# A change to a kernel

A Trainium2 kernel in Tile for eight cores. Each change is traced through the code before it is run; then its result is given, and at the end why.

## The inputs

The reference program's inputs, by name, type and shape, before any split over the cores:

~~~text
x: bfloat16 [1, 384, 384, 128]
L0_conv_norm_g: bfloat16 [128]
L0_conv_norm_b: bfloat16 [128]
L0_conv_Wl: bfloat16 [128, 128]
L0_conv_bl: bfloat16 [128]
L0_conv_Wlg: bfloat16 [128, 128]
L0_conv_blg: bfloat16 [128]
L0_conv_Wr: bfloat16 [128, 128]
L0_conv_br: bfloat16 [128]
L0_conv_Wrg: bfloat16 [128, 128]
L0_conv_brg: bfloat16 [128]
L0_conv_onorm_g: bfloat16 [128]
L0_conv_onorm_b: bfloat16 [128]
L0_conv_Wout: bfloat16 [128, 128]
L0_conv_bout: bfloat16 [128]
L0_conv_Wg: bfloat16 [128, 128]
L0_conv_bg: bfloat16 [128]
L1_conv_W_left: bfloat16 [128, 128]
L1_conv_b_left: bfloat16 [128]
L1_conv_W_right: bfloat16 [128, 128]
L1_conv_b_right: bfloat16 [128]
L1_conv_W_gate: bfloat16 [128, 128]
L1_conv_b_gate: bfloat16 [128]
L1_conv_W_eq: bfloat16 [128, 128]
L1_conv_b_eq: bfloat16 [128]
L1_conv_W_out: bfloat16 [128, 128]
L1_conv_b_out: bfloat16 [128]
L1_conv_ln_scale: bfloat16 [128]
L1_conv_ln_bias: bfloat16 [128]
~~~

## The kernel

This version passes the check below.

~~~python
import contextlib
from concourse import mybir
from concourse.kernels.custom_comms.operand import get_peer_info
from concourse.libnrt import PhysicalAddress, logical_to_physical_core_id
from concourse.masks import make_identity
BF = mybir.dt.bfloat16
F32 = mybir.dt.float32
I32 = mybir.dt.int32
ALU = mybir.AluOpType
ACT = mybir.ActivationFunctionType
GROUPS = [list(range(8))]
ENG = mybir.EngineType
ORDERED = {ENG.PE, ENG.Activation, ENG.DVE}
N = 384
C = 128
ROWS = 48
NB = 4
RB = 12
EPS = 1e-5
MAGIC = 0x5F3759DF
NZ = 6
def input_shard_spec():
    return {"x": (None, ("core_a", "core_b", "hbm"), None, None)}
def _pa(arm, rank):
    logical = arm.logical - arm.logical % 8 + rank
    return PhysicalAddress.from_phys(logical_to_physical_core_id(logical, arm.node_id_4), node_id=arm.node_id_4)
def _variance(E, pool, st, v, n, tag):
    d = pool.tile([128, n], F32, tag=tag + "d", name=tag + "d")
    m = pool.tile([128, n], F32, tag=tag + "m", name=tag + "m")
    return [
        lambda: E.tensor_tensor(d, st[:, :, 1], st[:, :, 4], ALU.subtract),
        lambda: E.scalar_tensor_tensor(m, st[:, :, 2], EPS * C, st[:, :, 5], ALU.add, ALU.add),
        lambda: E.scalar_tensor_tensor(d, d, 0.25, d, ALU.mult, ALU.mult),
        lambda: E.scalar_tensor_tensor(v, m, 1.0 / C, d, ALU.mult, ALU.add),
    ]
def _rsqrt(E, pool, v, rstd, n, tag):
    i = pool.tile([128, n], I32, tag=tag + "i", name=tag + "i")
    y = pool.tile([128, n], F32, tag=tag + "y", name=tag + "y")
    t = pool.tile([128, n], F32, tag=tag + "t", name=tag + "t")
    def newton(out):
        return [
            lambda: E.tensor_tensor(t, y, y, ALU.mult),
            lambda: E.scalar_tensor_tensor(t, t, -0.5, v, ALU.mult, ALU.mult),
            lambda: E.scalar_tensor_tensor(out, t, 1.5, y, ALU.add, ALU.mult),
        ]
    return [
        lambda: E.tensor_scalar(i, v.bitcast(I32), 1, None, ALU.logical_shift_right),
        lambda: E.tensor_scalar(y.bitcast(I32), i, -1, MAGIC, ALU.mult, ALU.add),
    ] + newton(y) + newton(rstd)
def _moments(E, pool, st, nm, rstd, n, tag):
    v = pool.tile([128, n], F32, tag=tag + "v", name=tag + "v")
    steps = _variance(E, pool, st, v, n, tag)
    return steps[:1] + [lambda: E.tensor_tensor(nm, st[:, :, 1], st[:, :, 4], ALU.add)] + steps[1:] + [
        lambda: E.tensor_scalar(nm, nm, -0.5, None, ALU.mult)] + _rsqrt(E, pool, v, rstd, n, tag)
def _weave(main, chain):
    main, chain = list(main), list(chain)
    n, done = len(main), 0
    for k, one in enumerate(main):
        one()
        upto = -(-len(chain) * (k + 1) // n)
        for step in chain[done:upto]:
            step()
        done = upto
    for step in chain[done:]:
        step()
def kernel(tc, ins, outs):
    nc = tc.nc
    x, out = ins["x"], outs[0]
    V, S, G, T = nc.vector, nc.scalar, nc.gpsimd, nc.tensor
    NP = ROWS // 2
    with contextlib.ExitStack() as es, contextlib.ExitStack() as es_p1:
        const = es.enter_context(tc.sbuf_pool(name="const", bufs=1))
        big = es.enter_context(tc.sbuf_pool(name="big", bufs=1))
        lrp = es.enter_context(tc.sbuf_pool(name="lrp", bufs=1))
        LB = 8 * 48 * RB * 2
        L = [lrp.tile([128, 8, 3, 16, RB], BF, name=f"L{b}", offset=b * LB) for b in range(NB)]
        Rr = big.tile([128, 48, 3, 8, NB, 4], BF, name="Rr")
        sx = const.tile([128, ROWS], F32, name="sx")
        p1 = es_p1.enter_context(tc.sbuf_pool(name="p1", bufs=2, reuse_waits="tile"))
        X = [p1.tile([128, 4, 3, 128], BF, name=f"X{k}", bufs=1) for k in range(ROWS // 4)]
        def xrow(r):
            return X[r // 4][:, r % 4]
        def load_x(k):
            nc.sync.dma_start(out=X[k].rearrange("p r s c -> p r (s c)"),
                              in_=x[0, 4 * k:4 * k + 4].rearrange("r (p s) c -> p r (s c)", s=3))
        load_x(0)
        ident = const.tile([128, 128], BF, name="ident")
        make_identity(nc, ident)
        ones = const.tile([128, 1], BF, name="ones")
        V.memset(ones, 1.0)
        Wcat = const.tile([128, 512], BF, name="Wcat")
        Wout = const.tile([128, 128], BF, name="Wout")
        Wg = const.tile([128, 128], BF, name="Wg")
        Wle = const.tile([128, 128], BF, name="Wle")
        Wgate = const.tile([128, 128], BF, name="Wgate")
        WrF = const.tile([128, 128], F32, name="WrF")
        WoC = const.tile([128, 128], BF, name="WoC")
        CC = const.tile([128, 128], BF, name="CC")
        lnsb = const.tile([128, 2, 128], BF, name="lnsb")
        vec = const.tile([128, 16], F32, name="vec")
        bo, bgx, ble, bgt, b384, bout1 = (vec[:, k:k + 1] for k in range(6))
        warm = const.tile([128, 1], BF, name="warm")
        S.activation(warm, ones, ACT.Sigmoid)
        groups = [(0, 2), (2, 4), (4, 8)] + [(8, 12)] + [(a, a + 6) for a in range(12, ROWS, 6)]
        gst = {}
        def group_of(r):
            return next(k for k, (a, e) in enumerate(groups) if a <= r < e)
        def stats_rows(rows):
            main, chain = [], []
            for r in rows:
                g = group_of(r)
                r0, r1 = groups[g]
                if g not in gst:
                    gst[g] = [p1.tile([128, 18] + k, F32, name=nme, bufs=4)
                              for nme, k in (("st", [6]), ("nm", []), ("rstd", []))]
                st, nm, rstd = gst[g]
                for s in range(3):
                    main.append(lambda o=st[:, (r - r0) * 3 + s], i=xrow(r)[:, s]: V.bn_stats(o, i))
                if r == r1 - 1:
                    nt = 3 * (r1 - r0)
                    chain += _moments(V, p1, st[:, 0:nt], nm[:, 0:nt], rstd[:, 0:nt], nt, f"a{nt}_")
            return main, chain
        for rows in (range(0, 2), range(2, 4)):
            main, chain = stats_rows(rows)
            if rows[0] == 0:
                _weave(main, [])
                first = chain
            else:
                _weave(main, first)
                first = chain
        with tc.sbuf_pool(name="prep", bufs=1) as pp, tc.psum_pool(name="prepp", bufs=1) as pps:
            vrow = pp.tile([2, 128], BF, name="vrow")
            raw = pp.tile([128, 4, 128], BF, name="raw")
            brow = pp.tile([1, 4, 128], BF, name="brow")
            for k, nme in enumerate(("norm_g", "norm_b")):
                nc.scalar.dma_start(out=vrow[k:k + 1, :], in_=ins["L0_conv_" + nme][None, :])
            for k, nme in enumerate(("Wl", "Wr", "Wlg", "Wrg")):
                (nc.sync if k % 2 else nc.scalar).dma_start(out=raw[:, k], in_=ins["L0_conv_" + nme][:, :])
            for k, nme in enumerate(("bl", "br", "blg", "brg")):
                (nc.sync if k % 2 else nc.scalar).dma_start(out=brow[:, k], in_=ins["L0_conv_" + nme][None, :])
            vps = pps.tile([128, 2], BF, name="vps")
            T.transpose(vps, vrow, ident[0:2, 0:2])
            vc = pp.tile([128, 2], F32, name="vc")
            V.tensor_copy(vc, vps)
            A0 = pp.tile([128, 128], BF, name="A0")
            G.affine_select(out=A0, in_=ident, pattern=[[0, 128]], compare_op=ALU.is_gt,
                            fill=-1.0, base=127, channel_multiplier=-1)
            M = pp.tile([128, 128], BF, name="M")
            V.tensor_scalar(M, A0, vc[:, 0:1], None, ALU.mult)
            V.tensor_copy(M[:, 127:128], vc[:, 1:2])
            e127 = pp.tile([1, 128], BF, name="e127")
            V.memset(e127, 0.0)
            V.memset(e127[:, 127:128], 1.0)
            wps = pps.tile([128, 512], F32, name="wps")
            T.matmul(wps, M, raw.rearrange("c g h -> c (g h)"), start=True, stop=False)
            T.matmul(wps, e127, brow.rearrange("c g h -> c (g h)"), start=False, stop=True)
            V.tensor_copy(Wcat, wps)
        for k in range(1, ROWS // 4):
            load_x(k)
        late = _late_loads(nc, p1, ins)
        with tc.psum_pool(name="ps1", bufs=2, reuse_waits="tile") as ps1:
            zbuf = [p1.tile([128, 6, 128], BF, name=f"z{k}", bufs=1) for k in range(NZ)]
            for zb in zbuf:
                G.memset(zb[:, :, 127:128], 1.0)
            last = {}
            def normalise(t):
                r = 2 * t
                g = group_of(r)
                st, nm, rstd = gst[g]
                z = zbuf[t % NZ]
                for k in range(6):
                    rr = r + k // 3
                    i = (rr - groups[g][0]) * 3 + k % 3
                    eng = V if t == 0 and k % 2 else G
                    inst = eng.tensor_scalar(z[:, k, 0:127], xrow(rr)[:, k % 3, 0:127],
                                             nm[:, i:i + 1], rstd[:, i:i + 1], ALU.add, ALU.mult)
                last[G] = inst
            zTs = {}
            def transpose(t):
                r = 2 * t
                z = zbuf[t % NZ]
                zfull = ps1.tile([128, 8, 128], BF, name="zps")
                zps = zfull[:, 0:6]
                sxp = zfull[:, 6:8].rearrange("p a b -> p (a b)").bitcast(F32)
                for k in range(6):
                    T.transpose(zps[:, k], z[:, k], ident)
                for k in range(6):
                    T.matmul(sxp[:, k // 3:k // 3 + 1], xrow(r + k // 3)[:, k % 3], ones,
                             start=(k % 3 == 0), stop=(k % 3 == 2))
                zTs[t] = p1.tile([128, 6, 128], BF, name="zT")
                S.copy(zTs[t], zps)
                S.copy(sx[:, r:r + 2], sxp[:, 0:2])
            def project(t, LRs):
                r = 2 * t
                todo = []
                def gated(o, a, g):
                    last[V] = V.tensor_tensor(o, a, g, ALU.mult)
                zT = zTs[t]
                for q in range(2):
                    rr = r + q
                    pos = (rr % RB % 3) * 4 + rr % RB // 3
                    pr = ps1.tile([128, 3, 512], F32, name="pr")
                    for k in range(3):
                        T.matmul(pr[:, k], zT[:, 3 * q + k], Wcat, start=True, stop=True)
                    sg = p1.tile([128, 3, 256], BF, name="sg")
                    last[S] = S.activation(sg, pr[:, :, 256:512], ACT.Sigmoid)
                    lin = pr[:, :, 0:256]
                    if q:
                        lin = p1.tile([128, 3, 256], BF, name="lin")
                        S.copy(lin, pr[:, :, 0:256])
                    todo.append(lambda o=LRs[:, :, :, :, :, pos].rearrange("p l d s h -> p s (l d) h"),
                                a=lin.rearrange("p s (m h) -> p s m h", h=16),
                                g=sg.rearrange("p s (m h) -> p s m h", h=16): gated(o, a, g))
                return todo
            def exchange(b, LRs):
                Rt = p1.tile([128, 8, 3, 16, RB], BF, name="Rt")
                with tc.collective(replica_groups=GROUPS, shared_outs=[Rt, L[b]], sems=2) as cc:
                    inc = [cc.remote_dma_broadcast_einops(
                        dst.rearrange("p e s h r -> p e (s h r)"),
                        LRs[:, k].rearrange("p e s h r -> p e (s h r)"),
                        remote_sem=cc.sems[k], rearrange="R p S f -> S p R f")
                        for k, dst in ((1, Rt), (0, L[b]))]
                    cc.wait_inc(cc.sems[1], inc[0], acquire=[Rt])
                    cc.wait_inc(cc.sems[0], inc[1], acquire=[L[b]])
                return Rt
            def reorder(b, Rt, late):
                for sp, E in enumerate((G, V, S)):
                    with tc.issue_after(last[E].ins) if late else contextlib.nullcontext():
                        (E.copy if E is S else E.tensor_copy)(
                            Rr[:, :, sp, :, b, :],
                            Rt[:, :, :, :, sp * 4:sp * 4 + 4].rearrange("p e s h u -> p (s h) e u"))
            LRs, Rts = {}, {}
            ahead, chain = 4, first
            with tc.manual_schedule(engines=ORDERED):
                normalise(0)
                for t in range(-2, NP):
                    if t >= 0 and t % 6 == 0:
                        LRs[t // 6] = p1.tile([128, 2, 8, 3, 16, RB], BF, name="LRs")
                    upto = min(ROWS, ahead + (4 if t < 0 else 2))
                    main, chain_next = stats_rows(range(ahead, upto))
                    ahead = upto
                    if t >= 0:
                        main += project(t, LRs[t // 6])
                    if 0 <= t + 1 < NP:
                        transpose(t + 1)
                    _weave(main, chain)
                    chain = chain_next
                    if 0 < t + 2 < NP:
                        normalise(t + 2)
                    if t >= 6 and t % 6 == 1:
                        Rts[t // 6 - 1] = exchange(t // 6 - 1, LRs[t // 6 - 1])
                    if t >= 6 and t % 6 == 5:
                        reorder(t // 6 - 1, Rts[t // 6 - 1], True)
                Rts[NB - 1] = exchange(NB - 1, LRs[NB - 1])
                _late_weights(nc, p1, ps1, late, ident, Wout, Wg, Wle, Wgate, WrF, WoC, CC, lnsb,
                              bo, bgx, ble, bgt, b384, bout1)
                reorder(NB - 1, Rts[NB - 1], False)
        es_p1.close()
        with tc.sbuf_pool(name="p2", bufs=2, reuse_waits="tile") as p2, \
                tc.psum_pool(name="ps2", bufs=1, reuse_waits="tile") as ps2:
            crs, css, stats, xrs, subs = {}, {}, {}, {}, {}
            P = [{} for _ in range(ROWS // 2)]
            def bank2():
                return ps2.tile([128, 2, 512], F32, name="mm", bufs=3)
            def einsum_group(b, i):
                if i == 0:
                    css[b] = p2.tile([128, 8, RB, 3, 16], BF, name="cs", bufs=1)
                sp, half = i // 2, i % 2
                ep = bank2()
                for hl in range(8):
                    h = half * 8 + hl
                    for s in range(3):
                        T.matmul(ep[:, hl // 4, hl % 4 * 96:hl % 4 * 96 + 96],
                                 Rr[:, s * 16 + h, sp].rearrange("p e b u -> p (e b u)"),
                                 L[b][:, :, s, h, :], start=(s == 0), stop=(s == 2))
                for c in range(2):
                    dst = css[b][:, :, :, sp, half * 8 + c * 4:half * 8 + c * 4 + 4].rearrange("p d r l -> p (d r) l")
                    src = ep[:, c, 0:384].rearrange("p (l f) -> p f l", l=4)
                    (V.tensor_copy if (b == 0 and c) else S.copy)(dst, src)
            def core_exchange(b):
                cs = css[b]
                cr = p2.tile([128, 8, RB, 3, 16], BF, name="cr", bufs=3)
                with tc.collective(replica_groups=GROUPS, shared_outs=[cr], sems=1) as cc:
                    inc = cc.remote_dma_broadcast_einops(
                        cr.rearrange("p d r s h -> p d (r s h)"),
                        cs.rearrange("p d r s h -> p d (r s h)"),
                        remote_sem=cc.sems[0], rearrange="R p S f -> S p R f")
                    cc.wait_inc(cc.sems[0], inc, acquire=[cr])
                crs[b] = cr
                stats[b] = (p2.tile([128, RB * 3, 6], F32, name="st2"),
                            p2.tile([128, RB * 3], F32, name="nm2"),
                            p2.tile([128, RB * 3], F32, name="rstd2"))
            dve, chains = [], []
            def core_stats(b, lo, hi):
                st, nm, rstd = stats[b]
                main = [lambda t=t: V.bn_stats(st[:, t], crs[b][:, :, t // 3, t % 3, :]) for t in range(lo, hi)]
                return main
            def core_moments(b, lo, hi):
                st, nm, rstd = stats[b]
                return _moments(V, p2, st[:, lo:hi], nm[:, lo:hi], rstd[:, lo:hi], hi - lo, "b")
            def where(t):
                k = t // 2
                return k // 3, k % 3, t % 2
            def load(k):
                b, sub = k // 3, k % 3
                xrs[k] = p2.tile([128, 4, 3, 128], BF, name="xr", bufs=3)
                i0 = RB * b + sub
                nc.sync.dma_start(out=xrs[k].rearrange("p r s c -> p r (s c)"),
                                  in_=x[0, i0:i0 + 10:3].rearrange("r (p s) c -> p r (s c)", s=3))
            def mm(W, rhs):
                ps = bank2()
                for q in range(2):
                    T.matmul(ps[:, q, 0:N], W, rhs[:, q], start=True, stop=True)
                return ps
            def stage_a(t):
                b, sub, rp = where(t)
                d = P[t]
                xps = ps2.tile([128, 2, 3, 128], BF, name="tp", bufs=2)
                for q in range(2):
                    for s in range(3):
                        T.transpose(xps[:, q, s], xrs[t // 2][:, rp * 2 + q, s], ident)
                d["xT"] = xT = p2.tile([128, 2, N], BF, name="xT", bufs=6)
                S.activation(xT, xps.rearrange("h q s p -> h q (s p)"), ACT.Identity, bias=bout1)
            def stage_g0(t):
                d = P[t]
                gp = mm(Wg, d["xT"])
                d["g"] = p2.tile([128, 2, N], BF, name="g_", bufs=5)
                S.activation(d["g"], gp[:, :, 0:N], ACT.Sigmoid, bias=bgx)
            def stage_n(t):
                b, sub, rp = where(t)
                st, nm, rstd = stats[b]
                P[t]["n"] = n_ = p2.tile([128, 2, 3, 128], BF, name="n_", bufs=3)
                for q in range(2):
                    pos = sub * 4 + rp * 2 + q
                    for s in range(3):
                        i = pos * 3 + s
                        G.tensor_scalar(n_[:, q, s].rearrange("p (e h) -> p e h", e=8), crs[b][:, :, pos, s, :],
                                        nm[:, i:i + 1], rstd[:, i:i + 1], ALU.add, ALU.mult)
            def stage_b(t):
                n_ = P[t]["n"]
                nps = ps2.tile([128, 2, 3, 128], BF, name="tp", bufs=2)
                for q in range(2):
                    for s in range(3):
                        T.transpose(nps[:, q, s], n_[:, q, s], ident)
                P[t]["nT"] = p2.tile([128, 2, N], BF, name="nT")
                S.copy(P[t]["nT"], nps.rearrange("h q s p -> h q (s p)"))
            def stage_c(t):
                d = P[t]
                zo = mm(Wout, d["nT"])
                d["sz"] = p2.tile([128, 2], F32, name="sz", bufs=3)
                d["zg"] = p2.tile([128, 2, N], BF, name="zg", bufs=7)
                for q in range(2):
                    dve.append(lambda q=q: V.scalar_tensor_tensor(
                        d["zg"][:, q], zo[:, q, 0:N], bo, d["g"][:, q], ALU.add, ALU.mult,
                        accum_out=d["sz"][:, q:q + 1]))
                d["x1"] = p2.tile([128, 2, N], BF, name="x1", bufs=7)
                dve.append(lambda: V.tensor_tensor(d["x1"], d["zg"], d["xT"], ALU.add))
            def stage_d(t):
                d = P[t]
                gt = mm(Wgate, d["x1"])
                gs = p2.tile([128, 2, N], BF, name="gs")
                S.activation(gs, gt[:, :, 0:N], ACT.Sigmoid, bias=bgt)
                le = mm(Wle, d["x1"])
                rsp = le[:, 1, N:N + 2]
                b, sub, rp = where(t)
                i0 = b * RB + sub + rp * 6
                T.matmul(rsp, WrF, sx[:, i0:i0 + 4:3], start=True, stop=False)
                T.matmul(rsp, WrF, d["sz"], start=False, stop=True)
                d["y"] = y = d["zg"]
                rs = p2.tile([128, 2], F32, name="rs")
                d["Wi"] = p2.tile([128, 2, 128], BF, name="Wi", bufs=5)
                dve.append(lambda: V.tensor_scalar(rs, rsp, b384, None, ALU.add))
                dve.append(lambda: V.scalar_tensor_tensor(y, le[:, :, 0:N], ble, gs, ALU.add, ALU.mult))
                for q in range(2):
                    dve.append(lambda q=q: V.tensor_scalar(d["Wi"][:, q], WoC, rs[:, q:q + 1], None, ALU.mult))
            def finals(t):
                d = P[t]
                fin = bank2()
                for q in range(2):
                    for s in range(3):
                        f = fin[:, q, s * 128:s * 128 + 128]
                        T.matmul(f, d["y"][:, q, s * 128:s * 128 + 128], d["Wi"][:, q], start=True, stop=False)
                        T.matmul(f, d["x1"][:, q, s * 128:s * 128 + 128], CC, start=False, stop=True)
                return fin
            def stage_e(t):
                k, rp = t // 2, t % 2
                if rp == 0:
                    subs[k] = (p2.tile([128, 6, 6], F32, name="st3"), p2.tile([128, 6], F32, name="sq"))
                st, sq = subs[k]
                fin = finals(t)
                for i in range(6):
                    f = fin[:, i // 3, i % 3 * 128:i % 3 * 128 + 128]
                    if rp == 0:
                        dve.append(lambda i=i, f=f: V.bn_stats(st[:, i], f))
                    else:
                        junk = p2.tile([128, 128], BF, name="junk")
                        S.activation(junk, f, ACT.Square, accum_out=sq[:, i:i + 1])
            def stage_f(k):
                st, sq = subs[k]
                v = p2.tile([128, 2, 6], F32, name="v3")
                rs3 = p2.tile([128, 12], F32, name="rs3")
                subs[k] = (rs3, p2.tile([128, 12, 128], BF, name="o", bufs=3))
                chains.extend(_variance(V, p2, st, v[:, 0], 6, "f"))
                chains.append(lambda: V.tensor_scalar(v[:, 1], sq, 1.0 / C, EPS, ALU.mult, ALU.add))
                chains.extend(_rsqrt(V, p2, v.rearrange("p a b -> p (a b)"), rs3, 12, "f"))
            def stage_g(t):
                rs3, o = subs[t // 2]
                rp = t % 2
                fin = finals(t)
                o = o[:, rp * 6:rp * 6 + 6]
                for q in range(2):
                    for s in range(3):
                        S.activation(o[:, q * 3 + s], fin[:, q, s * 128:s * 128 + 128], ACT.Copy,
                                     scale=rs3[:, rp * 6 + q * 3 + s:rp * 6 + q * 3 + s + 1])
                G.tensor_tensor(o, o, lnsb[:, 0:1].to_broadcast([128, 6, 128]), ALU.mult)
                G.tensor_tensor(o, o, lnsb[:, 1:2].to_broadcast([128, 6, 128]), ALU.add)
            def send(k):
                o = subs[k][1].rearrange("p (r s) c -> p r (s c)", s=3)
                b, sub = k // 3, k % 3
                if k % 2:
                    land = lrp.tile([128, 7, 4, N], BF, name=f"land{k}", offset=0)
                else:
                    land = p2.tile([128, 7, 4, N], BF, name="land", bufs=1)
                def rows(r):
                    i0 = ROWS * r + RB * b + sub
                    return out[0, i0:i0 + 10:3].rearrange("u (p s) c -> p u (s c)", s=3)
                with tc.collective(replica_groups=GROUPS, shared_outs=[land], sems=1, stream="land",
                                   alternate_barrier_sems=True) as cc:
                    for arm in tc.SwitchCoreId([mybir.EngineType.Pool, mybir.EngineType.SP], n=128):
                        me = arm.logical % 8
                        if me == 0:
                            cc.wait_entry_barrier(synchronizes=[land])
                            total = sum(bin(get_peer_info(_pa(arm, r), arm.pa).peer_dma_mask).count("1")
                                        for r in range(1, 8))
                            cc.wait_inc(cc.sems[0], total, acquire=[land])
                            nc.sync.dma_start(out=rows(0), in_=o)
                            for r in range(1, 8):
                                nc.sync.dma_start(out=rows(r), in_=land[:, r - 1])
                        else:
                            peer = get_peer_info(arm.pa, _pa(arm, 0))
                            cc.remote_dma(land[:, me - 1], o, remote_sem=cc.sems[0],
                                          pid=peer.peer_pid, routing_id=peer.peer_routing_id,
                                          dma_engine_mask=peer.peer_dma_mask)
            LEAD = 4
            load(0)
            load(1)
            load(2)
            with tc.manual_schedule(engines=ORDERED):
                for i in range(6):
                    einsum_group(0, i)
                core_exchange(0)
                stage_a(0)
                for t in range(LEAD):
                    stage_a(t + 1) if t + 1 < LEAD else None
                    stage_g0(t) if t + 1 < LEAD else None
                for i in range(6):
                    einsum_group(1, i)
                core_exchange(1)
                _weave(core_stats(0, 0, 12), [])
                _weave(core_stats(0, 12, 36), core_moments(0, 0, 12))
                _weave([], core_moments(0, 12, 36))
                stage_n(0)
                for t in range(NP + 8):
                    nb, i = t // 6 + 1, t % 6
                    if nb < NB and i:
                        lo, hi = ((0, 0), (0, 9), (9, 18), (18, 27), (27, 36), (36, 36))[i]
                        dve.extend(core_stats(nb, lo, hi))
                        if i == 5:
                            chains.extend(core_moments(nb, 0, 36))
                    if 1 <= t < NP + 1:
                        stage_c(t - 1)
                    if 3 <= t < NP + 3:
                        stage_d(t - 3)
                    if t < NP:
                        stage_b(t)
                    if t + LEAD - 1 < NP:
                        stage_g0(t + LEAD - 1)
                    if t + LEAD < NP:
                        stage_a(t + LEAD)
                        if t % 2 == 1 and (t + LEAD) // 2 + 1 < 12:
                            load((t + LEAD) // 2 + 1)
                    if 7 <= t < NP + 7:
                        stage_g(t - 7)
                    if 4 <= t < NP + 4:
                        stage_e(t - 4)
                    if t >= 6 and t % 2 == 0 and t // 2 - 3 < 12:
                        stage_f(t // 2 - 3)
                    if t < 6:
                        einsum_group(2 + t // 3, t % 3 * 2)
                        einsum_group(2 + t // 3, t % 3 * 2 + 1)
                    _weave(dve, chains)
                    dve.clear()
                    chains.clear()
                    if t + 1 < NP:
                        stage_n(t + 1)
                    if t == 3:
                        core_exchange(2)
                    if t == 6:
                        core_exchange(3)
                    if t >= 9 and t % 2 == 1:
                        send((t - 9) // 2)
def _late_loads(nc, pp, ins):
    cols = ("L0_conv_onorm_g", "L0_conv_onorm_b", "L0_conv_bout", "L0_conv_bg", "L1_conv_b_left",
            "L1_conv_b_right", "L1_conv_b_gate", "L1_conv_b_eq", "L1_conv_b_out")
    vrow = pp.tile([9, 128], BF, name="vrow2", bufs=1)
    for k, nme in enumerate(cols):
        nc.sync.dma_start(out=vrow[k:k + 1, :], in_=ins[nme][None, :])
    w5 = pp.tile([128, 7, 128], BF, name="w5", bufs=1)
    for k, nme in enumerate(("L0_conv_Wout", "L0_conv_Wg", "L1_conv_W_left", "L1_conv_W_eq",
                             "L1_conv_W_gate", "L1_conv_W_out", "L1_conv_W_right")):
        nc.sync.dma_start(out=w5[:, k], in_=ins[nme][:, :])
    lnrow = pp.tile([1, 2, 128], BF, name="lnrow", bufs=1)
    nc.sync.dma_start(out=lnrow[:, 0], in_=ins["L1_conv_ln_scale"][None, :])
    nc.sync.dma_start(out=lnrow[:, 1], in_=ins["L1_conv_ln_bias"][None, :])
    return vrow, w5, lnrow
def _late_weights(nc, pp, pps, late, ident, Wout, Wg, Wle, Wgate, WrF, WoC, CC, lnsb,
                  bo, bgx, ble, bgt, b384, bout1):
    V, T = nc.vector, nc.tensor
    vrow, w5, lnrow = late
    psb = pps.tile([128, 8, 128], BF, name="zps").rearrange("p a b -> p (a b)")
    ps = psb.bitcast(F32)
    T.transpose(psb[:, 0:9], vrow, ident[0:9, 0:9])
    vb = pp.tile([128, 9], BF, name="vb")
    V.tensor_copy(vb, psb[:, 0:9])
    vc = pp.tile([128, 9], F32, name="vc2")
    V.tensor_copy(vc, vb)
    og, ob, bout0, bg0, bl1, br1, bgate1, beq1, bo1 = (vc[:, k:k + 1] for k in range(9))
    onesr = pp.tile([1, 128], BF, name="onesr")
    V.memset(onesr, 1.0)
    T.matmul(ps[:, 256:512], onesr, lnrow.rearrange("a b c -> a (b c)"), start=True, stop=True)
    V.tensor_copy(lnsb, ps[:, 256:512].rearrange("p (b c) -> p b c", b=2))
    V.tensor_scalar(Wout, w5[:, 0], og, None, ALU.mult)
    V.tensor_copy(Wg, w5[:, 1])
    V.tensor_tensor(Wle, w5[:, 2], w5[:, 3], ALU.add)
    V.tensor_copy(Wgate, w5[:, 4])
    V.tensor_copy(WrF, w5[:, 6])
    for k, (W, j) in enumerate(((w5[:, 0], 1), (Wg, 8), (Wle, 8), (Wgate, 8))):
        T.matmul(ps[:, 64 + k:65 + k], W, vb[:, j:j + 1], start=True, stop=True)
    V.tensor_tensor(bo, ps[:, 64:65], bout0, ALU.add)
    V.tensor_tensor(bgx, bg0, ps[:, 65:66], ALU.subtract)
    V.tensor_tensor(ble, bl1, beq1, ALU.add)
    V.tensor_tensor(ble, ble, ps[:, 66:67], ALU.subtract)
    V.tensor_tensor(bgt, bgate1, ps[:, 67:68], ALU.subtract)
    V.tensor_scalar(b384, br1, float(N), None, ALU.mult)
    V.tensor_copy(bout1, bo1)
    V.tensor_scalar(CC, ident, -1.0 / C, None, ALU.add)
    woT = pp.tile([128, 128], BF, name="woT")
    T.transpose(psb[:, 0:128], w5[:, 5], ident)
    V.tensor_copy(woT, psb[:, 0:128])
    T.matmul(ps[:, 128:256], woT, CC, start=True, stop=True)
    V.tensor_copy(WoC, ps[:, 128:256])
~~~

## The check

Each version is built for the chip and then run in the instruction-level simulator with its race detector on. The run must end, and the outputs must be finite and agree with the reference within bounds. A version can fail by a data race, a semaphore race, a deadlock, NaN or inf, wrong values, a read of memory that it has not written, or a refusal by the build. The simulator fills memory that was never written with NaN and refuses most reads of bytes that still belong to an earlier tile. Tile gives a tile its slot at its first write; tiles of one tag take their slots in the order in which the code first writes them, while other ready work may be reordered; a deadlock over slots is found when the kernel is built.

## Change 1, to the kernel above

~~~diff
--- before.py
+++ after.py
@@ -10,7 +10,7 @@
 ACT = mybir.ActivationFunctionType
 GROUPS = [list(range(8))]
 ENG = mybir.EngineType
-ORDERED = {ENG.PE, ENG.Activation, ENG.DVE}
+ORDERED = {ENG.PE, ENG.Activation, ENG.DVE, ENG.Pool}
 N = 384
 C = 128
 ROWS = 48
@@ -63,6 +63,12 @@
         done = upto
     for step in chain[done:]:
         step()
+class _Opened:
+    def __init__(self, manager):
+        self.manager = manager
+        self.cc = manager.__enter__()
+    def close(self):
+        self.manager.__exit__(None, None, None)
 def kernel(tc, ins, outs):
     nc = tc.nc
     x, out = ins["x"], outs[0]
@@ -162,7 +168,6 @@
             zbuf = [p1.tile([128, 6, 128], BF, name=f"z{k}", bufs=1) for k in range(NZ)]
             for zb in zbuf:
                 G.memset(zb[:, :, 127:128], 1.0)
-            last = {}
             def normalise(t):
                 r = 2 * t
                 g = group_of(r)
@@ -172,9 +177,8 @@
                     rr = r + k // 3
                     i = (rr - groups[g][0]) * 3 + k % 3
                     eng = V if t == 0 and k % 2 else G
-                    inst = eng.tensor_scalar(z[:, k, 0:127], xrow(rr)[:, k % 3, 0:127],
-                                             nm[:, i:i + 1], rstd[:, i:i + 1], ALU.add, ALU.mult)
-                last[G] = inst
+                    eng.tensor_scalar(z[:, k, 0:127], xrow(rr)[:, k % 3, 0:127],
+                                      nm[:, i:i + 1], rstd[:, i:i + 1], ALU.add, ALU.mult)
             zTs = {}
             def transpose(t):
                 r = 2 * t
@@ -191,44 +195,48 @@
                 S.copy(zTs[t], zps)
                 S.copy(sx[:, r:r + 2], sxp[:, 0:2])
             def project(t, LRs):
+                todo = []
                 r = 2 * t
-                todo = []
+                def place(rr):
+                    return (rr % RB % 3) * 4 + rr % RB // 3
                 def gated(o, a, g):
-                    last[V] = V.tensor_tensor(o, a, g, ALU.mult)
-                zT = zTs[t]
-                for q in range(2):
-                    rr = r + q
-                    pos = (rr % RB % 3) * 4 + rr % RB // 3
-                    pr = ps1.tile([128, 3, 512], F32, name="pr")
-                    for k in range(3):
-                        T.matmul(pr[:, k], zT[:, 3 * q + k], Wcat, start=True, stop=True)
-                    sg = p1.tile([128, 3, 256], BF, name="sg")
-                    last[S] = S.activation(sg, pr[:, :, 256:512], ACT.Sigmoid)
+                    V.tensor_tensor(o, a, g, ALU.mult)
+                swap = place(r) > place(r + 1)
+                p0, p1_ = sorted((place(r), place(r + 1)))
+                for s in range(3):
+                    pr = ps1.tile([128, 2, 512], F32, name="pr", bufs=3)
+                    for q in range(2):
+                        T.matmul(pr[:, q], zTs[t][:, 3 * (q ^ swap) + s], Wcat, start=True, stop=True)
+                    sg = p1.tile([128, 2, 256], BF, name="sg", bufs=4)
+                    S.activation(sg, pr[:, :, 256:512], ACT.Sigmoid)
                     lin = pr[:, :, 0:256]
-                    if q:
-                        lin = p1.tile([128, 3, 256], BF, name="lin")
+                    if s == 2 or (s == 1 and t % 2):
+                        lin = p1.tile([128, 2, 256], BF, name="lin", bufs=3)
                         S.copy(lin, pr[:, :, 0:256])
-                    todo.append(lambda o=LRs[:, :, :, :, :, pos].rearrange("p l d s h -> p s (l d) h"),
+                    todo.append(lambda o=LRs[:, :, :, s, :, p0:p1_ + 1:p1_ - p0].rearrange("p l d h r -> p r (l d) h"),
                                 a=lin.rearrange("p s (m h) -> p s m h", h=16),
                                 g=sg.rearrange("p s (m h) -> p s m h", h=16): gated(o, a, g))
                 return todo
-            def exchange(b, LRs):
+            def announce(b):
                 Rt = p1.tile([128, 8, 3, 16, RB], BF, name="Rt")
-                with tc.collective(replica_groups=GROUPS, shared_outs=[Rt, L[b]], sems=2) as cc:
-                    inc = [cc.remote_dma_broadcast_einops(
-                        dst.rearrange("p e s h r -> p e (s h r)"),
-                        LRs[:, k].rearrange("p e s h r -> p e (s h r)"),
-                        remote_sem=cc.sems[k], rearrange="R p S f -> S p R f")
-                        for k, dst in ((1, Rt), (0, L[b]))]
-                    cc.wait_inc(cc.sems[1], inc[0], acquire=[Rt])
-                    cc.wait_inc(cc.sems[0], inc[1], acquire=[L[b]])
+                return Rt, _Opened(tc.collective(replica_groups=GROUPS, shared_outs=[Rt, L[b]], sems=2))
+            def exchange(b, LRs, opened):
+                Rt, op = opened
+                cc = op.cc
+                inc = [cc.remote_dma_broadcast_einops(
+                    dst.rearrange("p e s h r -> p e (s h r)"),
+                    LRs[:, k].rearrange("p e s h r -> p e (s h r)"),
+                    remote_sem=cc.sems[k], rearrange="R p S f -> S p R f")
+                    for k, dst in ((1, Rt), (0, L[b]))]
+                cc.wait_inc(cc.sems[1], inc[0], acquire=[Rt])
+                cc.wait_inc(cc.sems[0], inc[1], acquire=[L[b]])
+                op.close()
                 return Rt
-            def reorder(b, Rt, late):
+            def reorder(b, Rt):
                 for sp, E in enumerate((G, V, S)):
-                    with tc.issue_after(last[E].ins) if late else contextlib.nullcontext():
-                        (E.copy if E is S else E.tensor_copy)(
-                            Rr[:, :, sp, :, b, :],
-                            Rt[:, :, :, :, sp * 4:sp * 4 + 4].rearrange("p e s h u -> p (s h) e u"))
+                    (E.copy if E is S else E.tensor_copy)(
+                        Rr[:, :, sp, :, b, :],
+                        Rt[:, :, :, :, sp * 4:sp * 4 + 4].rearrange("p e s h u -> p (s h) e u"))
             LRs, Rts = {}, {}
             ahead, chain = 4, first
             with tc.manual_schedule(engines=ORDERED):
@@ -236,7 +244,7 @@
                 for t in range(-2, NP):
                     if t >= 0 and t % 6 == 0:
                         LRs[t // 6] = p1.tile([128, 2, 8, 3, 16, RB], BF, name="LRs")
-                    upto = min(ROWS, ahead + (4 if t < 0 else 2))
+                    upto = min(ROWS, ahead + (4 if t < 1 else 2))
                     main, chain_next = stats_rows(range(ahead, upto))
                     ahead = upto
                     if t >= 0:
@@ -247,14 +255,16 @@
                     chain = chain_next
                     if 0 < t + 2 < NP:
                         normalise(t + 2)
-                    if t >= 6 and t % 6 == 1:
-                        Rts[t // 6 - 1] = exchange(t // 6 - 1, LRs[t // 6 - 1])
-                    if t >= 6 and t % 6 == 5:
-                        reorder(t // 6 - 1, Rts[t // 6 - 1], True)
-                Rts[NB - 1] = exchange(NB - 1, LRs[NB - 1])
+                    if t >= 0 and t % 6 == 3:
+                        opened = announce(t // 6)
+                    if t >= 6 and t % 6 == 0:
+                        Rts[t // 6 - 1] = exchange(t // 6 - 1, LRs[t // 6 - 1], opened)
+                    if t >= 6 and t % 6 == 4:
+                        reorder(t // 6 - 1, Rts[t // 6 - 1])
+                Rts[NB - 1] = exchange(NB - 1, LRs[NB - 1], opened)
                 _late_weights(nc, p1, ps1, late, ident, Wout, Wg, Wle, Wgate, WrF, WoC, CC, lnsb,
                               bo, bgx, ble, bgt, b384, bout1)
-                reorder(NB - 1, Rts[NB - 1], False)
+                reorder(NB - 1, Rts[NB - 1])
         es_p1.close()
         with tc.sbuf_pool(name="p2", bufs=2, reuse_waits="tile") as p2, \
                 tc.psum_pool(name="ps2", bufs=1, reuse_waits="tile") as ps2:
@@ -277,16 +287,17 @@
                     dst = css[b][:, :, :, sp, half * 8 + c * 4:half * 8 + c * 4 + 4].rearrange("p d r l -> p (d r) l")
                     src = ep[:, c, 0:384].rearrange("p (l f) -> p f l", l=4)
                     (V.tensor_copy if (b == 0 and c) else S.copy)(dst, src)
-            def core_exchange(b):
-                cs = css[b]
-                cr = p2.tile([128, 8, RB, 3, 16], BF, name="cr", bufs=3)
-                with tc.collective(replica_groups=GROUPS, shared_outs=[cr], sems=1) as cc:
-                    inc = cc.remote_dma_broadcast_einops(
-                        cr.rearrange("p d r s h -> p d (r s h)"),
-                        cs.rearrange("p d r s h -> p d (r s h)"),
-                        remote_sem=cc.sems[0], rearrange="R p S f -> S p R f")
-                    cc.wait_inc(cc.sems[0], inc, acquire=[cr])
-                crs[b] = cr
+            def core_announce(b):
+                crs[b] = p2.tile([128, 8, RB, 3, 16], BF, name="cr", bufs=3)
+                return _Opened(tc.collective(replica_groups=GROUPS, shared_outs=[crs[b]], sems=1))
+            def core_exchange(b, op):
+                cs, cr, cc = css[b], crs[b], op.cc
+                inc = cc.remote_dma_broadcast_einops(
+                    cr.rearrange("p d r s h -> p d (r s h)"),
+                    cs.rearrange("p d r s h -> p d (r s h)"),
+                    remote_sem=cc.sems[0], rearrange="R p S f -> S p R f")
+                cc.wait_inc(cc.sems[0], inc, acquire=[cr])
+                op.close()
                 stats[b] = (p2.tile([128, RB * 3, 6], F32, name="st2"),
                             p2.tile([128, RB * 3], F32, name="nm2"),
                             p2.tile([128, RB * 3], F32, name="rstd2"))
@@ -414,59 +425,68 @@
                                      scale=rs3[:, rp * 6 + q * 3 + s:rp * 6 + q * 3 + s + 1])
                 G.tensor_tensor(o, o, lnsb[:, 0:1].to_broadcast([128, 6, 128]), ALU.mult)
                 G.tensor_tensor(o, o, lnsb[:, 1:2].to_broadcast([128, 6, 128]), ALU.add)
-            def send(k):
-                o = subs[k][1].rearrange("p (r s) c -> p r (s c)", s=3)
-                b, sub = k // 3, k % 3
+            def land_announce(k):
                 if k % 2:
                     land = lrp.tile([128, 7, 4, N], BF, name=f"land{k}", offset=0)
                 else:
                     land = p2.tile([128, 7, 4, N], BF, name="land", bufs=1)
+                return land, _Opened(tc.collective(replica_groups=GROUPS, shared_outs=[land], sems=1, stream="land",
+                                                   alternate_barrier_sems=True))
+            def send(k, opened):
+                o = subs[k][1].rearrange("p (r s) c -> p r (s c)", s=3)
+                b, sub = k // 3, k % 3
+                land, op = opened
+                cc = op.cc
                 def rows(r):
                     i0 = ROWS * r + RB * b + sub
                     return out[0, i0:i0 + 10:3].rearrange("u (p s) c -> p u (s c)", s=3)
-                with tc.collective(replica_groups=GROUPS, shared_outs=[land], sems=1, stream="land",
-                                   alternate_barrier_sems=True) as cc:
-                    for arm in tc.SwitchCoreId([mybir.EngineType.Pool, mybir.EngineType.SP], n=128):
-                        me = arm.logical % 8
-                        if me == 0:
-                            cc.wait_entry_barrier(synchronizes=[land])
-                            total = sum(bin(get_peer_info(_pa(arm, r), arm.pa).peer_dma_mask).count("1")
-                                        for r in range(1, 8))
-                            cc.wait_inc(cc.sems[0], total, acquire=[land])
-                            nc.sync.dma_start(out=rows(0), in_=o)
-                            for r in range(1, 8):
-                                nc.sync.dma_start(out=rows(r), in_=land[:, r - 1])
-                        else:
-                            peer = get_peer_info(arm.pa, _pa(arm, 0))
-                            cc.remote_dma(land[:, me - 1], o, remote_sem=cc.sems[0],
-                                          pid=peer.peer_pid, routing_id=peer.peer_routing_id,
-                                          dma_engine_mask=peer.peer_dma_mask)
+                for arm in tc.SwitchCoreId([ENG.Pool, ENG.SP], n=128):
+                    me = arm.logical % 8
+                    if me == 0:
+                        cc.wait_entry_barrier(synchronizes=[land])
+                        total = sum(bin(get_peer_info(_pa(arm, r), arm.pa).peer_dma_mask).count("1")
+                                    for r in range(1, 8))
+                        cc.wait_inc(cc.sems[0], total, acquire=[land])
+                        nc.sync.dma_start(out=rows(0), in_=o)
+                        for r in range(1, 8):
+                            nc.sync.dma_start(out=rows(r), in_=land[:, r - 1])
+                    else:
+                        peer = get_peer_info(arm.pa, _pa(arm, 0))
+                        cc.remote_dma(land[:, me - 1], o, remote_sem=cc.sems[0],
+                                      pid=peer.peer_pid, routing_id=peer.peer_routing_id,
+                                      dma_engine_mask=peer.peer_dma_mask)
+                op.close()
             LEAD = 4
             load(0)
             load(1)
             load(2)
             with tc.manual_schedule(engines=ORDERED):
+                op = core_announce(0)
                 for i in range(6):
                     einsum_group(0, i)
-                core_exchange(0)
-                stage_a(0)
+                core_exchange(0, op)
+                op = core_announce(1)
                 for t in range(LEAD):
-                    stage_a(t + 1) if t + 1 < LEAD else None
-                    stage_g0(t) if t + 1 < LEAD else None
+                    stage_a(t)
+                    if t:
+                        stage_g0(t - 1)
                 for i in range(6):
                     einsum_group(1, i)
-                core_exchange(1)
+                core_exchange(1, op)
                 _weave(core_stats(0, 0, 12), [])
-                _weave(core_stats(0, 12, 36), core_moments(0, 0, 12))
-                _weave([], core_moments(0, 12, 36))
+                _weave(core_stats(0, 12, 24), core_moments(0, 0, 12))
                 stage_n(0)
+                dve.extend(core_stats(0, 24, 36))
                 for t in range(NP + 8):
                     nb, i = t // 6 + 1, t % 6
-                    if nb < NB and i:
-                        lo, hi = ((0, 0), (0, 9), (9, 18), (18, 27), (27, 36), (36, 36))[i]
-                        dve.extend(core_stats(nb, lo, hi))
-                        if i == 5:
-                            chains.extend(core_moments(nb, 0, 36))
+                    if nb < NB and i < 4:
+                        dve.extend(core_stats(nb, i * 9, i * 9 + 9))
+                    if t == 1:
+                        chains.extend(core_moments(0, 12, 36))
+                    if nb < NB and i == 4:
+                        chains.extend(core_moments(nb, 0, 36))
+                    if t >= 8 and t % 2 == 0:
+                        opened = land_announce((t - 8) // 2)
                     if 1 <= t < NP + 1:
                         stage_c(t - 1)
                     if 3 <= t < NP + 3:
@@ -485,20 +505,20 @@
                         stage_e(t - 4)
                     if t >= 6 and t % 2 == 0 and t // 2 - 3 < 12:
                         stage_f(t // 2 - 3)
-                    if t < 6:
-                        einsum_group(2 + t // 3, t % 3 * 2)
-                        einsum_group(2 + t // 3, t % 3 * 2 + 1)
+                    for i in range((t - 1) * 2, (t - 1) * 2 + 2):
+                        if 0 <= i < 12:
+                            einsum_group(2 + i // 6, i % 6)
                     _weave(dve, chains)
                     dve.clear()
                     chains.clear()
                     if t + 1 < NP:
                         stage_n(t + 1)
-                    if t == 3:
-                        core_exchange(2)
-                    if t == 6:
-                        core_exchange(3)
+                    if t in (2, 5):
+                        op = core_announce(t // 3 + 2)
+                    if t in (4, 7):
+                        core_exchange(t // 3 + 1, op)
                     if t >= 9 and t % 2 == 1:
-                        send((t - 9) // 2)
+                        send((t - 9) // 2, opened)
 def _late_loads(nc, pp, ins):
     cols = ("L0_conv_onorm_g", "L0_conv_onorm_b", "L0_conv_bout", "L0_conv_bg", "L1_conv_b_left",
             "L1_conv_b_right", "L1_conv_b_gate", "L1_conv_b_eq", "L1_conv_b_out")
~~~

### Trace

1. Hunks in order.
   - `ORDERED` gains `ENG.Pool`, so both manual blocks keep the Pool order as written.
   - `_Opened` splits a collective into an enter and a `close()`.
   - `last` and `issue_after` go.
   - `project` now loops over s instead of rows: `pr` [128,2,512] with 3 bufs, `sg` 4 bufs, `lin` 3 bufs, and a stepped slice of `LRs`.
   - `announce`/`exchange` split on tags `Rt`, `L[b]`; `reorder` moves to t%6==4; the stats lookahead becomes 4 for t<1.
   - Phase 2 splits `core_announce`/`core_exchange` (tag `cr`) and `land_announce`/`send`, and shifts `core_stats`, `core_moments` and the einsums of b=2,3.

2. PSUM in phase 1. `pr` is 2×512×4 = 4096 B, two banks; three bufs make six. `zps` is 8×128×2 = 2048 B, one bank, two bufs. The sum is eight banks, as before (3×2+2). Each matmul of `project` writes `pr[:, q]`, 512 fp32, exactly one bank, which the Trainium skill's PSUM page gives as the limit. Every matmul into `pr` is `start=True, stop=True`, so clearing a bank's bits there harms no open group.

3. Are the rows placed right? `place` over rows 0..11 gives 0,4,8,1,5,9,2,6,10,3,7,11.
   - t=0: p0=0, p1_=4, slice 0:5:4 → {0,4}, swap False.
   - t=1: places 8 and 1, swap True, slice 1:9:7 → {1,8}. q=0 then uses `zTs[t][:, 3*1+s]`, row 3, whose place is 1. Correct.
   - t=4: 10 and 3, swap, 3:11:7 → {3,10}. t=5: 7:12:4 → {7,11}.
   
   Twelve rows fill all twelve positions once. The output view is p, r(2), (l d)(16), h(16); l's step 4608 is 8×576, so l and d merge. Input `lin` is p, 2, 16, 16. The shapes agree, and the lambda binds o, a and g as defaults.

4. Operands of `gated`: `lin` is PSUM for s=0, and for s=1 on even t; `sg` is always SBUF. One PSUM input on VectorE is legal. With `lin` copied, both inputs start at partition 0.

5. Slots in `project`. Three `pr`, three `sg`, at most two `lin` are written per trip, and read in the same trip's `_weave`. The next trip's second `sg` waits for a `gated` of the trip before; that VectorE work depends on nothing in the next trip's ScalarE stream. `transpose(t+1)` follows the three matmul pairs on PE and in PSUM uses `zps` only. No cycle arises.

6. Space: `sg` goes from 2×1536 to 4×1024, `lin` stays 3072. Growth is 1024 B per partition. Summing the main tiles (Rr 36864, lrp 36864, X 36864, LRs 36864, Rt 18432, z 9216, zT 3072, `sg`+`lin` 7168, and about 13 KB of rest) gives about 198 KB against about 208 KiB. More than 5 KiB remains.

7. Stats lookahead: t=-2 rows 4–7, t=-1 rows 8–11, t=0 rows 12–15, then two per trip. Group (12,18) ends at t=1, its chain runs at t=2, and `normalise(6)` comes at t=4. Do the four `st`/`nm`/`rstd` slots hold? Group (24,30) first writes at t=5 into the slot of (4,8), whose last reader `normalise(3)` is at t=1. Group (42,48) starts at t=14; (18,24) was last read by `normalise(11)` at t=9. All readers precede.

8. Phase 1 exchanges. Announces come at t=3,9,15,21; exchanges at 6,12,18 and after the loop; reorders at 10,16,22 and the end. Only one collective is open at a time, and `opened` is never replaced before use. `exchange(0)` at t=6 follows the weave of t=5, which writes the last of `LRs[0]`. `LRs[2]` at t=12 takes that slot after its send. `Rt[2]` is announced at t=15, after `reorder(0)` at t=10 read `Rt[0]`; `Rt[3]` at t=21, after t=16. With Pool ordered, the announce also stands behind the Pool copy of `reorder`, and the VectorE and ScalarE copies are tracked accesses of the tile.

9. Does a peer's write touch memory in use between announce and exchange? `L[b]` has no earlier user and is read only in phase 2, after `acquire=[L[b]]`. The open window at t=9–12 contains `reorder(0)`, which reads `Rt[0]`, the other slot. What the collective's enter and exit emit is not printed; the order enter, sends, waits, exit is kept.

10. Phase 2 statistics. Before the loop, stats 0–24 and moments 0–12 of b=0. `stage_n(0)` and `stage_n(1)` use i=0..11. Stats 24–36 run at t=0, moments 12–36 at t=1, and `stage_n(2)`, i=12.., comes at the end of t=1. In time. For nb=1: nine per trip at t=0..3, moments at t=4, `stage_n(6)` at the end of t=5. For nb=2: t=6 reads `stats[2]`, made by `core_exchange(2)` at t=4 (4//3+1=2). For nb=3: t=12, exchange at t=7 (7//3+1=3). `nm2` of b=2 is first written at t=10; the slot's last reader is `stage_n(5)` at t=4.

11. Einsums: t=1,2,3 give b=2 groups 0–5; t=4,5,6 give b=3. At t=4 `einsum_group(3,0)` writes `css[3]`, bufs=1, before `core_exchange(2)` appears in the code. Is this a deadlock now that Pool is ordered? ScalarE stalls on its copy until `css[2]` has been sent. Pool must reach the send: ahead of it stand `core_announce(2)` (t=2, a free third `cr` slot) and `stage_n(5)`. That needs the `n_` slot of trip 2, released by `stage_b(2)` on PE at t=2, and moments from t=1. No item depends on the ScalarE copy; `css[2]` was complete at t=3. Pool proceeds and ScalarE resumes.

12. The same test over cores: entry for b=2 needs each core's announce at t=2, which precedes any such stall. `core_announce(3)` at t=5 reuses the slot of `cr` 0; its last reader, `stage_n(5)`, is at the end of t=4, earlier in Pool order. `core_exchange(3)` at t=7 needs `css[3]`, completed at t=6.

13. `mm` slots at t=6: zo, gt, le, g0, fin, two einsums over three bufs. The tiles read by `dve` are released in list order; that list's inputs at t=6 (`crs[2]`, PE results already issued ahead of the einsums) need no later PE work. `stage_f(0)` needs `sq` from t=5. No cycle.

14. Landing: announce k at t=8+2k, send k at t=9+2k; t ends at 31, so k=0..11 in both. `land` is 21504 B over `L[0]`..`L[2]`; `land1` is announced at t=10, after the last `L` read at t=6. `land2` (t=12) follows `send(0)` at t=9, and `land3` (t=14) follows `send(1)` at t=11. Each announce still follows the previous send, so the alternating barrier semaphores see the former sequence. Core 0's wait in `send(0)` needs peers that require of the other cores only their announces at t=8. `o` of k=3, written at t=13, follows `send(0)`.

15. Names: `contextlib` is still used, `last` has no remaining reader, `ENG.SP` exists on the enum, and the loop's reused `i` is not read after the einsums.

16. Weighing: no fault is found. The riskiest new access is a peer's write into `cr` 3 once announced at t=5; the line that closes it is `stage_n(t + 1)` at t=4, the last reader of `crs[0]`, before `op = core_announce(t // 3 + 2)`. The remaining doubt is the unprinted collective code under a fixed Pool order. A pass is forecast.

Verdict before the run: it passes the check (chance of passing: 80 in 100).

### Result

The version passed the check.

## Why change 1 passed

A near version read memory that it had not written, or went out of bounds:

~~~text
concourse.bass_interp.WorkerFailure: Worker process crashed during simulation: 2 (exit code 1), 3 (exit code 1), 4 (exit code 1), 7 (exit code 1), 8 (exit code 1)
Worker 2 raised RuntimeError: Attempt to read data for sbuf tensor st2_1900 (id: 292) accessed memory that's potentially conflicting with
- z2_264 (line 168, id: 67)
(The other workers' errors are in this exception's `raised`, and on stderr.)
~~~

From that version to this one:

~~~diff
--- before.py
+++ after.py
@@ -478,9 +478,10 @@
                 stage_n(0)
                 dve.extend(core_stats(0, 24, 36))
-                chains.extend(core_moments(0, 12, 36))
                 for t in range(NP + 8):
                     nb, i = t // 6 + 1, t % 6
                     if nb < NB and i < 4:
                         dve.extend(core_stats(nb, i * 9, i * 9 + 9))
+                    if t == 1:
+                        chains.extend(core_moments(0, 12, 36))
                     if nb < NB and i == 4:
                         chains.extend(core_moments(nb, 0, 36))
~~~

The place that could most easily have broken is `core_moments(0, 12, 36)`, whose first step reads columns 1 and 4 of all of `st[:, 12:36]`.

The near version queued it before the loop, so it met the trip that was still writing those entries. At t=0 `dve` holds 12 `bn_stats` from `core_stats(0, 24, 36)` plus 9 from `core_stats(1, 0, 9)`, 21 in all, and the chain has 14 steps. `_weave` runs ceil(14·1/21) = 1 chain step after the first item. Only entry 24 of 24..35 is written then. The VectorE order is kept as written by `ORDERED`, so entries 25 to 35 are read in bytes that still belong to phase 1. The message shows this: a read of `st2_1900` conflicts with `z2_264`. It does not name the block, but only b=0 fits the differing lines.

In this version `if t == 1:` queues the chain one trip later. `_weave` of t=0 with no chain emits all 21 statistics first, and the chain at t=1 still ends before `stage_n(2)`, its first reader. The same spacing holds for later blocks: the last nine statistics come at `i < 4`, the moments at `i == 4`.

The deciding rule is in the code: `_weave` puts chain steps between main items, so a chain step must not be woven in ahead of its own inputs.

The trace in hindsight. The forecast was right. Step 10 decided it: statistics 24–36 at t=0, moments at t=1, `stage_n(2)` at the end of t=1. It did not spell out that `_weave` would interleave the two within one trip, which is what makes the separation necessary, and step 16 ranked the `cr` 3 access above it.

Step 9 rested on left-out lines, the collective's enter and exit. The pass settles in the build and the simulator the doubts of steps 9, 11 and 16 about the split collectives under a fixed Pool order; it settles nothing about the chip.

To carry over. When statistics and the chain that reduces them are moved between lists that are woven together, count the interleave by hand and check that every entry the chain's first step reads is emitted before that step.
